# A change to a kernel

A Trainium2 kernel in raw Bass. Each change is traced through the code before it is run; then its result is given, and at the end why.

## The inputs

From the reference program:

~~~python
kernel_name = 'mk_xattn_ffn_d2_seqx_r4_fa2ed1'
~~~

The reference program's inputs, by name, type and shape:

~~~text
x: float32 [4, 1024, 256]
ctx_768: float32 [4, 77, 192]
mask_BxS2_bk0: bool [4, 77]
mask_BxS2_bf1: bool [4, 77]
L0_xattn_ln_x_g: float32 [192]
L0_xattn_ln_x_b: float32 [192]
L0_xattn_ln_l_g: float32 [256]
L0_xattn_ln_l_b: float32 [256]
L0_xattn_qn_g: float32 [64]
L0_xattn_kn_g: float32 [64]
L0_xattn_Wq: float32 [256, 256]
L0_xattn_Wkv: float32 [512, 192]
L0_xattn_Wlkv: float32 [512, 256]
L0_xattn_Wo: float32 [256, 256]
L0_xattn_bo: float32 [256]
L0_ffn_router_w: float32 [8, 256]
L0_ffn_w1: float32 [8, 1024, 256]
L0_ffn_b1: float32 [8, 1024]
L0_ffn_w2: float32 [8, 256, 1024]
L0_ffn_b2: float32 [8, 256]
L1_xattn_Wq: float32 [256, 256]
L1_xattn_Wk: float32 [192, 256]
L1_xattn_Wv: float32 [192, 256]
L1_xattn_Wo: float32 [256, 256]
L1_ffn_gate_w: float32 [256, 8]
L1_ffn_w1: float32 [8, 256, 512]
L1_ffn_w2: float32 [8, 256, 512]
L1_ffn_w3: float32 [8, 512, 256]
~~~

## The kernel

This version passes the check below. Parts that the changes do not touch are left out, as marked.

~~~python
from contextlib import ExitStack
import concourse.bass as bass
from concourse import mybir
F32 = mybir.dt.float32
F16 = mybir.dt.float16
I32 = mybir.dt.int32
U32 = mybir.dt.uint32
U8 = mybir.dt.uint8
ALU = mybir.AluOpType
ACT = mybir.ActivationFunctionType
AX = mybir.AxisListType
P = 128
B = 4
S = 1024
T = B * S // P
TB = S // P
D = 256
# ... lines 18 to 27 left out
E = 8
F0, F1 = 1024, 512
WS = 64.0
class Names:
    pass
class Mem:
    def __init__(self, nc, stack):
        self.nc, self.stack, self.own = nc, stack, []
    def sb(self, name, shape, dt=F32):
        return self.stack.enter_context(self.nc.sbuf_tensor(name, shape, dt))
    def ps(self, name, shape, dt=F32):
        return self.stack.enter_context(self.nc.psum_tensor(name, shape, dt))
    def sem(self, name):
        handle = self.nc.alloc_semaphore(name=name)
        self.own.append(handle)
        return handle
# ... lines 44 to 61 left out
    g.expert = mem.sb("expert", [1, NT], I32)
    g.slot_token = mem.sb("slot_token", [P, BLOCKS], U32)
    g.slot_weight = mem.sb("slot_weight", [P, BLOCKS])
# ... lines 65 to 74 left out
def attention0_inputs(nc, g, a):
    with ExitStack() as st:
# ... lines 77 to 100 left out
        own = m.sb("own", [P, 8])
# ... lines 102 to 110 left out
        hi_done, kt_done, kt_ev = m.sem("c_hi"), m.sem("c_ktd"), m.sem("c_ktev")
# ... lines 112 to 116 left out
        def _(sp):
# ... lines 118 to 131 left out
        def _(act):
# ... lines 133 to 151 left out
            act.activation(lnT[:, 0], tr[:, 2, 0:B * M].rearrange("p (b m) -> p b m", b=B), ACT.Identity,
                           bias=bx[:, 0:1], scale=gx[:, 0:1]).then_inc(ev, 1)
# ... lines 154 to 173 left out
        def _(pool):
# ... lines 175 to 198 left out
        def _(dve):
# ... lines 200 to 262 left out
        def _(pe):
# ... lines 264 to 308 left out
def summarise(dve, g, run, t0, t1, twice):
    seen = 7 * (run - 1)
    tmp, ve = g.stat_tmp[:, :, t0:t1], g.stat_ve[:, t0:t1]
    stats, steps = g.stats[:, t0:t1, :], g.stat_steps
# ... lines 313 to 326 left out
def attention0(nc, g, a):
# ... lines 328 to 331 left out
    EACH = TB * B // E
    with ExitStack() as st:
# ... lines 334 to 341 left out
        hl = m.sb("hl0", [P, 2, 2, 2 * H0, HD0], F16)
# ... lines 343 to 350 left out
        raw = m.sb("w_raw0", [P, 2, PIECE])
        split = m.sb("w_split0", [P, 2, 2, PIECE], F16)
# ... lines 353 to 362 left out
        py = hi[:, 1, :].rearrange("p (c d) -> p c d", c=2)
# ... lines 364 to 367 left out
        hi_done, lo_done, t3_done, e3_done = m.sem("l_hi"), m.sem("l_lo"), m.sem("l_t3"), m.sem("l_e3")
# ... lines 369 to 372 left out
        w_ld, w_kept = ([m.sem(f"a_{n}{i}") for i in range(2)] for n in ("w_ld", "w_kept"))
        w_hi, w_lo = m.sem("a_w_hi"), m.sem("a_w_lo")
# ... lines 375 to 378 left out
        def _(sp):
# ... lines 380 to 388 left out
            def fetch(j):
                src, first = g.pieces[0][j % EACH]
                fetched = src(j // EACH)
                sp.dma_start(raw[:, j % 2:j % 2 + 1, :].rearrange("p o (k n) -> p (o k) n", k=fetched.shape[1]), fetched
                             ).then_inc(w_ld[j % 2], 16)
# ... lines 394 to 427 left out
        def _(pe):
# ... lines 429 to 462 left out
            def scores(b, n):
                u, k = divmod(n, KT)
                half, pair = divmod(u, 2)
# ... lines 466 to 512 left out
            def body(b, more):
                first = b * TB
                pipeline([(lambda l: turn_z(first, l), 0, 2), (lambda l: project(first, l), 1, 2),
                          (lambda l: turn_parts(first, l), 4, 0), (lambda l: l >= TB - 2 and scores(b, l - TB + 2), 3, 0)])
                for n in range(STEPS):
                    if n % 2 == 0:
                        if n:
                            scores(b, n + 1)
                        if n + 2 < STEPS:
                            scores(b, n + 2)
                    values(b, n)
                    u, k = divmod(n, KT)
                    if u > 0 and k == 1:
                        denominators(b, u - 1)
                    if u == 2 and k == 6:
                        output(b, 0)
                if more:
                    turn_z(first + TB, 0)
                denominators(b, UNITS - 1)
                if more:
                    turn_z(first + TB, 1)
                    pe.wait_ge(o_done, UNITS * b + UNITS - 1)
                    project(first + TB, 0)
                output(b, 1)
                if more:
                    project(first + TB, 1)
                pe.wait_ge(x_done, UNITS * b + UNITS)
# ... lines 540 to 545 left out
        def _(act):
            def gain_and_shift(first, l):
# ... lines 548 to 551 left out
                for k in range(2):
                    last = act.activation(lnT[:, i, k, :], zT[:, k, :], ACT.Identity, bias=bl[:, k:k + 1],
                                          scale=gl[:, k:k + 1])
# ... lines 555 to 562 left out
            def high(first, l):
                t, i = first + l, l % 2
                act.wait_ge(n_done, t + 1)
                if l >= 2:
                    act.wait_ge(t3_done, t - 1)
                act.copy(hl[:, i, 0], qk[:, i]).then_inc(hi_done, 1)
# ... lines 569 to 572 left out
            def weight_high(b, q):
                act.wait_ge(w_ld[q % 2], 16 * (TB // 2) * b + 16 * (q // 2) + 16)
                act.wait_ge(w_kept[q % 2], 16 * (TB // 2) * b + 16 * (q // 2) + 16)
                act.mul(split[:, q % 2, 0, :], raw[:, q % 2, :], WS).then_inc(w_hi, 1)
            def exponentials(b, n):
# ... lines 578 to 588 left out
                bias = g.shift[:, B:B + 1] if k < TB else cshift[:]
                act.activation(pr[0:r, n % 4], sc[0:r, n % 2], ACT.Exp, bias=bias).then_inc(e_done, 1)
# ... lines 591 to 595 left out
            def body(b, more):
                first = b * TB
                pipeline([(lambda l: high(first, l), 3, 0), (lambda l: gain_and_shift(first, l), 0, 2),
                          (lambda l: squares(first, l), 1, 2), (lambda l: parts_out(first, l), 4, 0),
                          (lambda l: l % 2 and weight_high(b, l // 2), 1, 0),
                          (lambda l: l >= TB - 2 and exponentials(b, l - TB + 2), 4, 0)])
                for n in range(2, STEPS):
                    exponentials(b, n)
                if more:
                    head(first + TB)
# ... lines 606 to 621 left out
        def _(pool):
# ... lines 623 to 628 left out
            with pool.Fori(0, B) as b:
                pool.wait_ge(mm_done, b * TB + 1)
                pool.tensor_copy(cshift[:], g.shift[0:M, bass.ds(b, 1)]).then_inc(vc_done, 1)
                pool.tensor_copy(kT[:, :, :, S:S + M], g.kctx[:, :, bass.ds(2 * b, 2), 0:M]).then_inc(vc_done, 1)
                pool.tensor_copy(v[0:M, TB, :], g.vctx[:, bass.ds(b, 1), :].rearrange("p o d -> p (o d)")).then_inc(vc_done, 1)
# ... lines 634 to 638 left out
        def _(dve):
            def center(first, l):
# ... lines 641 to 643 left out
                dve.tensor_scalar(z[:, i:i + 1, :], g.x[:, bass.ds(t, 1), :], g.mean[:, bass.ds(t, 1)],
                                  g.rstd[:, bass.ds(t, 1)], ALU.subtract, ALU.mult).then_inc(z_done, 1)
# ... lines 646 to 652 left out
            def norm(first, l):
                t, i = first + l, l % 2
                dve.wait_ge(rn_done, t + 1)
                if l >= 2:
                    dve.wait_ge(hi_done, t - 1)
# ... lines 658 to 664 left out
            def low(first, l):
                t, i = first + l, l % 2
                dve.wait_ge(hi_done, t + 1)
                dve.tensor_tensor(hl[:, i, 1], qk[:, i], hl[:, i, 0], ALU.subtract).then_inc(lo_done, 1)
            def normalise(b, u):
                half, pair = divmod(u, 2)
# ... lines 671 to 686 left out
            def weight_low(b, q):
                dve.wait_ge(w_hi, TB * b + q + 1)
                dve.scalar_tensor_tensor(split[:, q % 2, 1, :], raw[:, q % 2, :], WS, split[:, q % 2, 0, :],
                                         ALU.mult, ALU.subtract).then_inc(w_lo, 1)
            def body(b, more):
                first = b * TB
                pipeline([(lambda l: center(first, l), -1, 2), (lambda l: low(first, l), 3, 0),
                          (lambda l: norm(first, l), 2, 0), (lambda l: sums(first, l), 1, 0), (lambda l: l % 2 and weight_low(b, l // 2), 1, 0)])
                if not more:
                    dve.wait_ge(st_done, LAST)
                    summarise(dve, g, 2, 0, LAST, False)
                for n in range(STEPS):
                    u, k = divmod(n, KT)
                    sum_up(dve, b, n)
                    if u > 0 and k == 2:
                        normalise(b, u - 1)
                    if k == 6:
                        weight_low(b, 4 + u)
                    if u == 2 and k == 7:
                        residual(b, 0)
                if more:
                    center(first + TB, 0)
                    center(first + TB, 1)
                normalise(b, UNITS - 1)
                residual(b, 1)
            center(0, 0)
            center(0, 1)
            batches(dve, body)
            dve.wait_ge(st_done, T)
def hold(eng, g, sem, value):
    eng.wait_ge(sem, value)
    eng.wait_ge(g.consts, 4)
C = 2
BLOCKS = (2 * B * S + E * (P - 1)) // P
PAIRS = (2 * B * S // P - E) // C
# ... lines 722 to 727 stand in the diff
def bring_home(eng, g, layer, e):
    if e > 0:
        eng.wait_ge(g.w_home[layer], 32 * e)
    first = 0
    for home in g.homes:
        n = home.shape[3]
        eng.dma_start(home[:, :, e, :], g.parts[layer][:, :, e, first:first + n]).then_inc(g.w_home[layer], 16)
        first += n
def route(nc, g, layer):
# ... lines 737 to 740 left out
    with ExitStack() as st:
        m = Mem(nc, st)
        nm = g.name
        z = m.sb(nm("z"), [P, R, D])
        parts = g.x[:].bitcast(F16)
# ... lines 746 to 748 left out
        zTs = m.sb(nm("zTs"), [P, 2, 2, P])
# ... lines 750 to 752 left out
        tiles = m.sb(nm("tiles"), [P, NT, E])
        after, ecol, odd_col = m.sb(nm("after"), [P, NT, E]), m.sb(nm("ecol"), [P, NT]), m.sb(nm("odd_col"), [P, NT])
        lanes = m.sb(nm("lanes"), [P, P])
        blocks = m.sb(nm("blocks"), [P, BLOCKS])
# ... lines 757 to 762 left out
        slot, lane, place, block_of, low8, token, share = (m.sb(nm(f"s{i}"), [P, 2, T]) for i in range(7))
# ... lines 764 to 768 left out
        pz = [m.ps(nm(f"pz{i}"), [P, 4, P]) for i in range(2)]
# ... lines 770 to 773 left out
        z_done, hi_done, lo_done = m.sem(nm("z_")), m.sem(nm("hi")), m.sem(nm("lo"))
# ... lines 775 to 784 left out
        def _(sp):
            def store(b):
                sp.wait_ge(lo_done, TB * (b + 1))
                sp.dma_start(g.zrows[b * S:(b + 1) * S, :].rearrange("(t p) d -> p t d", p=P),
                             parts[:, b * TB:(b + 1) * TB, :]).then_inc(stored, 16)
# ... lines 790 to 797 left out
        def _(pool):
# ... lines 799 to 810 left out
        def _(pe):
# ... lines 812 to 846 left out
        def _(act):
            def copy_out(t):
# ... lines 849 to 851 left out
                act.copy(zTs[:, t % 2], pz[t % 2][:, 0:2, :]).then_inc(ev, 1)
            def token_high(t):
                if t % TB == 0:
                    act.wait_ge(g.x_home, 16 * (B * layer + t // TB + 1))
                act.copy(parts[:, t, 0:D], z[:, t % R, :]).then_inc(hi_done, 1)
# ... lines 857 to 869 left out
            for n in range(0, SETS, 2):
                if n:
                    act.wait_ge(lane_act, n // 2)
                for w in range(WAYS):
                    c = n * WAYS + w
                    last = act.activation(apart[:, w, :], lanes[:], ACT.Abs,
                                          bias=lane[:].rearrange("p k t -> p (k t)")[:, c:c + 1])
# ... lines 877 to 880 left out
                act.activation(lane_hot[0][:], apart[:], ACT.Relu, bias=g.ones[:, 0:1], scale=-1.0).then_inc(lane_act, 1)
# ... lines 882 to 886 left out
        def _(dve):
            def center(t):
                if t >= R:
                    dve.wait_ge(t_done, t - R + 1)
                dve.tensor_scalar(z[:, t % R, :], g.x[:, t, :], g.mean[:, t:t + 1], g.rstd[:, t:t + 1],
                                  ALU.subtract, ALU.mult).then_inc(z_done, 1)
            def token_low(t):
                dve.wait_ge(hi_done, t + 1)
                dve.tensor_tensor(parts[:, t, D:2 * D], z[:, t % R, :], parts[:, t, 0:D], ALU.subtract
                                  ).then_inc(lo_done, 1)
# ... lines 897 to 901 left out
            def choose(b):
# ... lines 903 to 921 left out
                dve.tensor_tensor(sm[:, ts], m1[:, ts], m0[:, ts], ALU.subtract).then_inc(shifted, 1)
# ... lines 923 to 933 left out
            for t in range(T):
                token_low(t)
                if t + R < T:
                    dve.wait_ge(lo_done, t + 1)
# ... lines 938 to 986 left out
            def same_block(n):
# ... lines 988 to 991 left out
                if n % 2:
                    dve.tensor_tensor(lane_hot[1][:], per_lane(lanes, P), per_column(place, n, P), ALU.is_equal
                                      ).then_inc(lane_dve, 1)
            same_block(0)
            for i in range(SETS):
                hot = block_hot[i % 2]
                dve.wait_ge(same_done, i + 1)
                dve.tensor_tensor(hot[:, :, 1, :], hot[:, :, 0, :], per_column(share, i, BLOCKS), ALU.mult
# ... lines 1000 to 1006 left out
            step(dve.tensor_tensor(after[:], tiles[:], over_t(odd_end[:], NT), ALU.is_ge))
            step(dve.tensor_reduce(odd_col[:], after[:], AX.X, ALU.add))
            step(dve.tensor_scalar(odd_col[:], odd_col[:], float(E - 1), None, ALU.min))
            step(dve.tensor_tensor(tiles[:], tiles[:], over_t(pair_end[:], NT), ALU.is_ge))
            step(dve.tensor_reduce(ecol[:], tiles[:], AX.X, ALU.add))
            step(dve.scalar_tensor_tensor(ecol[:], ecol[:], float(E), ecol[:], ALU.is_lt, ALU.mult))
            step(dve.tensor_tensor(ecol[:], ecol[:], odd_col[:], ALU.add))
            step(dve.tensor_copy(g.expert[:], ecol[0:1, :]))
            dve.wait_ge(inv_done, COLS)
            step(dve.tensor_tensor(g.slot_token[:], pinv[:, 0:BLOCKS], spare[:, 0:BLOCKS], ALU.add))
            step(dve.tensor_copy(g.slot_weight[:], pinv[:, BLOCKS:2 * BLOCKS]))
# ... lines 1018 to 1028 stand in the diff
        zt = m.sb(nm("zt"), [P, 2, C, 2 * D], F16)
        zTs = m.sb(nm("zTt"), [P, 2, 4, C * P], F16)
        h32 = m.sb(nm("h32"), [P, 2, C * C * P])
        gt = m.sb(nm("g32"), [P, 2, C * C * P]) if layer else None
        hh = m.sb(nm("hh"), [P, 2, NF, C * P], F16)
        hl = m.sb(nm("hl"), [P, 2, NF, C * P], F16)
        ysb = m.sb(nm("ysb"), [P, 2, C, D])
        if layer == 0:
# ... lines 1037 to 1050 stand in the diff
            w_hi, w_lo = m.sem("x_w_hi"), m.sem("x_w_lo")
        g_done = m.sem_if(layer == 1, nm("gd"))
        up_done, act_done = m.sem(nm("up")), m.sem(nm("act"))
        hi_done, lo_done, dn_done, yev = m.sem(nm("hid")), m.sem(nm("lod")), m.sem(nm("dn")), m.sem(nm("yev"))
# ... lines 1055 to 1111 stand in the diff
                gather(i)
            for i in range(NT):
                if i + 3 < NT:
# ... lines 1115 to 1174 stand in the diff
            e = {i: expert_of(pe, i) for i in range(2)}
            turn(0)
            turn(1)
            up(0, e[0])
            for i in range(NT):
                if i + 1 < NT:
# ... lines 1181 to 1335 stand in the diff
    LAG = 4
    SLOT = 4
    C = 4
    SUMMARY = TB + LAG + 3
    with ExitStack() as st:
        m = Mem(nc, st)
        z = m.sb("z1", [P, 2, D])
        zT = m.sb("zT1", [P, 2, P])
        qT = m.sb("qT1", [P, 2, P])
# ... lines 1345 to 1356 left out
        psc = m.ps("psc1", [P, C, 512])
        pt = m.ps("pt1", [M, 2, 4, P])
        front = m.ps("front1", [P, 4, P])
        back = m.ps("back1", [P, 512])
        z_done, t_done, zT_ev, q_done, q_ev = (m.sem("b_" + n) for n in ("z", "t", "zTev", "q", "qev"))
        s_done, add_done, max_done, sub_done, e_done = (m.sem("b_" + n) for n in ("s", "add", "max", "sub", "e"))
        sum_done, r_done, n_done = (m.sem("b_" + n) for n in ("sum", "r", "n"))
# ... lines 1364 to 1367 left out
        ld = [m.sem(f"b_ld{i}") for i in range(2)]
# ... lines 1369 to 1371 left out
        def steps(eng, body):
            head = LAG + 1
            for c in range(-3, head):
                body(0, 0, c, lambda x: 0 <= x)
            with eng.Fori(0, B - 2) as n:
                for r in range(TB):
                    body(n * TB, n, head + r, lambda x: True)
            for c in range(head, 2 * TB + LAG + 2):
                body((B - 2) * TB, B - 2, c, lambda x: x < 2 * TB)
        @block.sync
        def _(sp):
            src = g.rows[0][0:B * S, :].rearrange("(t p) d -> p t d", p=P)
            for r in range(2):
                sp.dma_start(g.x[:, r:r + 1, :], src[:, r:r + 1, :]).then_inc(ld[r], 16)
            with sp.Fori(1, T // 2) as n:
                for r in range(2):
                    sp.wait_ge(ld[r], 16 * n)
                    sp.dma_start(g.x[:, bass.ds(2 * n + r, 1), :], src[:, bass.ds(2 * n + r, 1), :]).then_inc(ld[r], 16)
            for r in range(2):
                sp.wait_ge(ld[r], 16 * (T // 2))
# ... lines 1392 to 1397 left out
        def _(pe):
# ... lines 1399 to 1402 left out
            def body(base, b0, c, live):
# ... lines 1404 to 1468 left out
        def _(act):
            act.dma_start(at.wq[:], a["Wq1"].rearrange("(k p) n -> p k n", p=P)).then_inc(ld_q, 16)
            act.dma_start(at.k[:], g.second[0]).then_inc(ld_k, 16)
            act.dma_start(at.bias[:], g.second[2]).then_inc(ld_k, 16)
            act.dma_start(at.v[:], g.second[1]).then_inc(ld_v, 16)
            act.dma_start(at.wo[:], a["Wo1"].rearrange("(k p) n -> p k n", p=P)).then_inc(ld_o, 16)
            def body(base, b0, c, live):
                if live(c) and c % TB == 0:
                    if c > 0:
                        act.wait_ge(s_done, base + c)
                    else:
                        act.wait_ge(ld_k, 32)
                    act.copy(keys[:].rearrange("p (n h) o m -> p n h o m", n=1),
                             at.k[:, bass.ds(b0 + c // TB, 1)]).then_inc(k_done, 1)
                if live(c):
                    t = base + c
                    act.wait_ge(t_done, t + 1)
                    act.copy(zT[:], front[:, 0:2, :]).then_inc(zT_ev, 1)
                d = c - LAG
                if live(d):
                    t = base + d
                    for n in range(4):
                        act.wait_ge(pt_done, 4 * t + n + 1)
                        act.copy(pT[:, d % 2, 4 * n:4 * n + 4, :], pt[:, n % 2]).then_inc(pt_ev, 1)
                if live(c):
                    t = base + c
                    act.wait_ge(q_done, t + 1)
                    act.copy(qT[:], front[:, 2:4, :]).then_inc(q_ev, 1)
                if live(d):
                    act.wait_ge(o_done, base + d + 1)
                    act.copy(oT[:].rearrange("p n t -> p (n t)"), back[:, 0:2 * P]).then_inc(o_ev, 1)
                if live(d + 1) and (d + 1) % TB == 0:
                    if d + 1 == 0:
                        act.wait_ge(ld_v, 16)
                    act.copy(v[:].rearrange("p (o h) d -> p o h d", o=1), at.v[:, bass.ds(b0 + (d + 1) // TB, 1)]
                             ).then_inc(v_done, 1)
                if live(c - 2):
                    i, t = (c - 2) % SLOT, base + c - 2
                    act.wait_ge(sub_done, t + 1)
                    act.activation(s[:, i], s[:, i], ACT.Exp).then_inc(e_done, 1)
# ... lines 1509 to 1512 left out
        def _(pool):
            def body(base, b0, c, live):
                if c == SUMMARY:
                    roots(pool, g, 4, 0, LAST)
                if live(c + 1):
                    i = (c + 1) % R
                    pool.wait_ge(ve_done, base + c + 2)
                    pool.tensor_tensor(rstd[:, i:i + 1], ve[:, i:i + 1], g.neghalf[:, 0:1], ALU.pow).then_inc(root_done, 1)
                d = c - LAG
                if live(c - 3):
                    i = (c - 3) % SLOT
                    pool.wait_ge(r_done, base + c - 2)
                    pool.tensor_tensor(s[:, i], s[:, i], per_key(rs[:, i, :]), ALU.mult).then_inc(n_done, 1)
                if live(c - 1):
                    i = (c - 1) % SLOT
                    pool.wait_ge(max_done, base + c)
                    pool.tensor_tensor(s[:, i], s[:, i], per_key(mx[:, i, :]), ALU.subtract).then_inc(sub_done, 1)
            steps(pool, body)
        @block.vector
        def _(dve):
            def center(base, c):
# ... lines 1534 to 1538 left out
                dve.tensor_scalar(z[:, c % 2:c % 2 + 1, :], g.x[:, bass.ds(t, 1), :], mv[:, i, 0:1],
                                  rstd[:, i:i + 1], ALU.subtract, ALU.mult).then_inc(z_done, 1)
# ... lines 1541 to 1547 left out
            def tile_stats(base, b0, c):
                t = base + c
                dve.wait_ge(ld[c % 2], 16 * (TB // 2) * b0 + 16 * (c // 2) + 16)
                dve.wait_ge(g.consts, 4)
                dve.bn_stats(stats[:, c % R, :], g.x[:, bass.ds(t, 1), :]).then_inc(seen, 1)
            def body(base, b0, c, live):
# ... lines 1554 to 1568 left out
                if live(d):
# ... lines 1570 to 1574 left out
                    dve.bn_stats(g.stats[:, bass.ds(t, 1), :], xt).then_inc(st_done, 1)
# ... lines 1576 to 1621 left out
def program(nc, a, out):
# ... lines 1623 to 1627 left out
    g.rows = [nc.dram_tensor("token_rows", [B * S + SPARE, D], F32, kind="Internal").ap(), out]
    g.spare = [r[B * S:B * S + SPARE, :] for r in g.rows]
    g.parts = [nc.dram_tensor(f"weight_parts{i}", [P, 2, E, n], F16, kind="Internal").ap()
# ... lines 1631 to 1635 left out
    g.pieces = [[(rows_of(a["w1T"], 0, 1), 0), (rows_of(a["w1T"], 1, 1), PIECE),
                 (rows_of(a["w2T"], 0, 4), 2 * PIECE), (rows_of(a["w2T"], 4, 4), 3 * PIECE)],
                [(rows_of(a["u1"], 0, 2), 0), (rows_of(a["u2"], 0, 2), PIECE), (rows_of(a["u3"], 0, 4), 2 * PIECE)]]
    with ExitStack() as whole:
        mem = Mem(nc, whole)
        setup(nc, mem, g)
        with ExitStack() as st:
# ... lines 1643 to 1646 left out
            g.kctx = m.sb("kctx", [P, 2, 2 * B, MP], F16)
# ... lines 1648 to 1651 left out
            g.bl = m.sb("bl", [P, 2])
            g.bo = m.sb("bo_row", [P, D])
            g.wo = m.sb("wo0", [P, 2, D])
            attention0_inputs(nc, g, a)
            attention0(nc, g, a)
        wA = mem.sb("weights_a", [P, 2, E, 2 * F0], F16)
        def block_of(w, part, e, offset, n):
            return w[:, part, bass.ds(e, 1), offset:offset + n].rearrange("p o n -> p (o n)")
        with ExitStack() as st:
# ... lines 1661 to 1667 stand in the diff
            m = Mem(nc, st)
            at = Names()
            at.k = m.sb("kbd", [P, B, 2, 2, M])
            at.v = m.sb("vpad", [M, B, H1, 32])
            at.bias = m.sb("bias1", [P, B, M])
            at.wq = m.sb("wq1", [P, 2, D])
            at.wo = m.sb("wo1", [P, 2, D])
            attention1(nc, g, a, at)
        g.phase = "e1_"
        with ExitStack() as st:
# ... lines 1678 to 1684 stand in the diff
    import concourse.bacc as bacc
    from concourse.bass_utils import run_bass_kernel_spmd
    nc = bacc.Bacc("TRN2", target_bir_lowering=False, num_devices=1)
    arrays = {f"in_{name}": array for name, array in host_arrays(inputs).items()}
    views = {name[3:]: nc.dram_tensor(name, array.shape, mybir.dt.from_np(array.dtype), kind="ExternalInput").ap()
             for name, array in arrays.items()}
    out = nc.dram_tensor("out_dram", (B * S + SPARE, D), F32, kind="ExternalOutput").ap()
    program(nc, views, out)
    return run_bass_kernel_spmd(nc, [arrays], core_ids=[0]).results[0]["out_dram"][:B * S].reshape(B, S, D)
~~~

## The check

Each version is built for the chip and then run in the instruction-level simulator with its race detector on. The run must end, and the outputs must be finite and agree with the reference within bounds. A version can fail by a data race, a semaphore race, a deadlock, NaN or inf, wrong values, a read of memory that it has not written, or a refusal by the build. The simulator fills memory that was never written with NaN and refuses most reads of bytes that still belong to an earlier tile.

## Change 1, to the kernel above

~~~diff
--- before.py
+++ after.py
@@ -722,6 +722,7 @@
 NT = PAIRS + BLOCKS - C * PAIRS
 PIECE = 1024
 SPARE = C * P
+SINGLES_FROM = 2 * PAIRS - NT
 AHEAD = 5
 AFTER = 2
 LAST = (B - 1) * TB
@@ -1018,11 +1019,27 @@
 def experts(nc, g, a, layer):
     F = F0 if layer == 0 else F1
     NF = F // P
-    UB = 2
-    HB = UB if layer == 0 else 1
     KINDS = 3
-    SPLIT = 1 + KINDS * E // 2
+    PIECES = KINDS * E
+    FIRST_PIECE = 2
     WATCHED = 8
+    single = [i > SINGLES_FROM and (i - SINGLES_FROM) % 2 == 1 for i in range(NT)]
+    cols = [1 if one else C for one in single]
+    per = [4 if one else 2 for one in single]
+    alone = [sum(single[:i]) for i in range(NT)]
+    column = [C * PAIRS + alone[i] if single[i] else C * (i - alone[i]) for i in range(NT)]
+    blocks = [sum(cols[:i]) for i in range(NT + 1)]
+    landed = [16 * sum(cols[i % 2:i + 1:2]) for i in range(NT)]
+    def bank_of(i, q):
+        return 2 * q if layer and single[i] else q
+    def read_out(i, q):
+        return blocks[i] + q % cols[i] + 1 if layer else 2 * blocks[i] + q + 1
+    def bank_free(i, q):
+        return next((read_out(j, p) for j in reversed(range(i)) for p in range(2 * cols[j]) if bank_of(j, p) == bank_of(i, q)), 0)
+    def out_of(i, c):
+        return 1 if single[i] else c
+    def out_free(i, c):
+        return next((blocks[j] + d + 1 for j in reversed(range(i)) for d in range(cols[j]) if out_of(j, d) == out_of(i, c)), 0)
     with ExitStack() as st:
         m = Mem(nc, st)
         nm = g.name
@@ -1037,14 +1054,16 @@
             b1 = m.sb(nm("b1"), [P, E, NF])
             b2 = m.sb(nm("b2"), [P, E, D])
         pz = [m.ps(nm(f"pzt{i}"), [P, 4, C * P], F16) for i in range(2)]
-        ph = m.ps(nm("ph"), [P, C * UB, C * C * P])
+        ph = m.ps(nm("ph"), [P, 4, C * C * P])
         py = [m.ps(nm(f"pyt{i}"), [P, 2, D]) for i in range(C)]
         ld = [m.sem(nm(f"zld{i}")) for i in range(2)]
         sto = [m.sem(nm(f"yst{i}")) for i in range(2)]
         t_done, zev = m.sem(nm("tt")), m.sem(nm("zev"))
         ybias = m.sem_if(layer == 0, nm("yb"))
+        flat = g.x[:].rearrange("p t d -> p (t d)")
+        own_w = flat[:, 4 * PIECE:8 * PIECE].bitcast(F16).rearrange("p (s o n) -> p s o n", s=2, o=2)
+        own_ld = [m.sem(nm(f"own_w{i}")) for i in range(2)]
         if layer == 0:
-            flat = g.x[:].rearrange("p t d -> p (t d)")
             raw = flat[:, 0:2 * PIECE].rearrange("p (s n) -> p s n", s=2)
             split = flat[:, 2 * PIECE:4 * PIECE].bitcast(F16).rearrange("p (s o n) -> p s o n", s=2, o=2)
             w_ld, w_kept = ([m.sem(f"x_{n}{i}") for i in range(2)] for n in ("w_ld", "w_kept"))
@@ -1055,57 +1074,68 @@
         recycle(nc, g, m)
         block = st.enter_context(nc.Block())
         up_w, down_w = g.up_w, g.down_w
-        def extent(i):
-            if i < PAIRS:
-                return C * i, C, 2
-            return i + PAIRS, 1, 4
-        def place(x, per):
-            return x.rearrange("p (f t) -> p f t", f=per)
-        def landed(i):
-            return 16 * C * (i // 2) if i < PAIRS else 16 * (i // 2 + PAIRS // 2)
         def expert_of(eng, i):
-            return eng.value_load(g.expert[0:1, bass.ds(i, 1)], min_val=0, max_val=E - 1)
+            n = PAIRS + alone[i] if single[i] else i - alone[i]
+            return eng.value_load(g.expert[0:1, n:n + 1], min_val=0, max_val=E - 1)
+        def units(i):
+            return range(2 * cols[i]) if layer == 0 else range(cols[i])
+        def hidden(x, q):
+            return x[:, q % 2]
+        def parted(x, i):
+            return x.rearrange("p (f t) -> p f t", f=per[i])
+        def finished(i):
+            return blocks[i - 1] if i >= 1 else 0
         @block.sync
         def _(sp):
+            def fetch_own(i):
+                k = alone[i]
+                if k >= 2:
+                    sp.wait_ge(up_done, 2 * blocks[i - 3])
+                e = expert_of(sp, i)
+                sp.dma_start(own_w[:, k % 2], g.parts[layer][:, :, bass.ds(e, 1), 0:2 * F0].rearrange("p w o n -> p w (o n)")
+                             ).then_inc(own_ld[k % 2], 16)
+            def fetch(j):
+                fetched = g.pieces[1][j % KINDS][0](j // KINDS)
+                sp.dma_start(raw[:, j % 2:j % 2 + 1, :].rearrange("p o (k n) -> p (o k) n", k=fetched.shape[1]), fetched
+                             ).then_inc(w_ld[j % 2], 16)
             if layer == 0:
                 sp.dma_start(b1[:], a["b1"]).then_inc(w_kept[0], 16)
                 sp.dma_start(b2[:], a["b2"].partition_broadcast(P)).then_inc(w_kept[1], 16)
             for e in range(AHEAD, E):
                 bring_home(sp, g, layer, e)
             if layer == 0:
-                def fetch(j):
-                    fetched = g.pieces[1][j % KINDS][0](j // KINDS)
-                    sp.dma_start(raw[:, j % 2:j % 2 + 1, :].rearrange("p o (k n) -> p (o k) n", k=fetched.shape[1]), fetched
-                                 ).then_inc(w_ld[j % 2], 16)
                 fetch(0)
                 fetch(1)
-                for j in range(KINDS * E):
+            for i in range(NT):
+                j = i - FIRST_PIECE
+                if layer == 0 and 0 <= j < PIECES:
                     first = g.pieces[1][j % KINDS][1]
                     sp.wait_ge(w_lo, j + 1)
                     sp.dma_start(g.parts[1][:, :, j // KINDS, first:first + PIECE], split[:, j % 2]
                                  ).then_inc(w_kept[j % 2], 16)
-                    if j + 2 < KINDS * E:
+                    if j + 2 < PIECES:
                         fetch(j + 2)
+                if single[i]:
+                    fetch_own(i)
+            if layer == 0:
                 for i in range(2):
-                    sp.wait_ge(w_kept[i], 16 * (KINDS * E // 2 + 1))
+                    sp.wait_ge(w_kept[i], 16 * (PIECES // 2 + 1))
             sp.wait_ge(g.w_home[layer], 32 * E)
         @block.gpsimd
         def _(pool):
             def gather(i):
                 if i >= 2:
                     pool.wait_ge(t_done, i - 1)
-                b, cols, _ = extent(i)
-                for c in range(cols):
-                    at = bass.IndirectOffsetOnAxis(ap=g.slot_token[:, b + c:b + c + 1], axis=0)
+                for c in range(cols[i]):
+                    at = bass.IndirectOffsetOnAxis(ap=g.slot_token[:, column[i] + c:column[i] + c + 1], axis=0)
                     pool.indirect_dma_start(zt[:, i % 2, c, :], None, g.zrows, at).then_inc(ld[i % 2], 16)
             def add_rows(i):
                 s = i % 2
                 if i > 0:
-                    pool.wait_ge(sto[1 - s], landed(i - 1) + 16 * extent(i - 1)[1])
-                b, cols, _ = extent(i)
-                for c in range(cols):
-                    pool.wait_ge(yev, b + c + 1)
-                    at = bass.IndirectOffsetOnAxis(ap=g.slot_token[:, b + c:b + c + 1], axis=0)
+                    pool.wait_ge(sto[1 - s], landed[i - 1])
+                for c in range(cols[i]):
+                    pool.wait_ge(yev, blocks[i] + c + 1)
+                    at = bass.IndirectOffsetOnAxis(ap=g.slot_token[:, column[i] + c:column[i] + c + 1], axis=0)
                     pool.indirect_dma_start(g.rows[layer], at, ysb[:, s, c, :], None, compute_op=ALU.add
                                             ).then_inc(sto[s], 16)
             for i in range(3):
@@ -1115,60 +1145,54 @@
                     gather(i + 3)
                 add_rows(i)
             for i in (NT - 2, NT - 1):
-                pool.wait_ge(sto[i % 2], landed(i) + 16)
+                pool.wait_ge(sto[i % 2], landed[i])
         @block.tensor
         def _(pe):
             def turn(i):
                 s = i % 2
-                _, cols, _ = extent(i)
-                pe.wait_ge(ld[s], landed(i) + 16 * cols)
+                pe.wait_ge(ld[s], landed[i])
                 if i >= 2:
                     pe.wait_ge(zev, i - 1)
-                for c in range(cols):
+                for c in range(cols[i]):
                     for k in range(4):
                         last = pe.transpose(pz[s][:, k, c * P:(c + 1) * P], zt[:, s, c, k * P:(k + 1) * P], g.ident16[:])
                 last.then_inc(t_done, 1)
+            def weights_up(i, e, wp, k, f):
+                if not single[i]:
+                    return up_w(wp, e, k, f)
+                first = g.up_at(k, f)
+                return own_w[:, alone[i] % 2, wp, first:first + P]
             def up(i, e):
                 s = i % 2
-                b, cols, per = extent(i)
-                single = i >= PAIRS
+                if single[i]:
+                    pe.wait_ge(own_ld[alone[i] % 2], 16 * (alone[i] // 2 + 1))
                 if i < WATCHED:
                     pe.wait_ge(g.w_home[layer], e * 32 + 32)
                 elif i == WATCHED:
                     pe.wait_ge(g.w_home[layer], 32 * E)
                 pe.wait_ge(zev, i + 1)
-                for q in range(UB * cols):
-                    bank = UB * s + q if single else q
-                    if i > 0:
-                        if layer == 0:
-                            pe.wait_ge(act_done, UB * b + q - 3)
-                        elif not single:
-                            pe.wait_ge(act_done if q < UB else g_done, b - C + q % UB + 1)
-                        elif i < PAIRS + 2:
-                            pe.wait_ge(g_done if s else act_done, C * PAIRS)
-                        else:
-                            pe.wait_ge(g_done if q else act_done, b - 1)
-                    out = place(ph[:, bank], per)
-                    for f in range(per):
+                for q in range(2 * cols[i]):
+                    if bank_free(i, q):
+                        pe.wait_ge(act_done if layer == 0 or q < cols[i] else g_done, bank_free(i, q))
+                    out = parted(ph[:, bank_of(i, q)], i)
+                    for f in range(per[i]):
                         n = 0
                         for k in range(2):
                             for wp, zp in ((0, 0), (0, 1), (1, 0)):
-                                last = pe.matmul(out[:, f, :], up_w(wp, e, k, per * q + f), zTs[:, s, 2 * zp + k, 0:cols * P],
-                                                 start=(n == 0), stop=(n == 5))
+                                last = pe.matmul(out[:, f, :], weights_up(i, e, wp, k, per[i] * q + f),
+                                                 zTs[:, s, 2 * zp + k, 0:cols[i] * P], start=(n == 0), stop=(n == 5))
                                 n += 1
                     last.then_inc(up_done, 1)
             def down(i, c, e):
-                s = i % 2
-                b, cols, _ = extent(i)
                 if c == 0:
-                    pe.wait_ge(hi_done, HB * (b + cols))
-                    pe.wait_ge(lo_done, HB * (b + cols))
-                if i > 0:
-                    pe.wait_ge(yev, b + c - 1)
+                    pe.wait_ge(hi_done, len(units(i)) // cols[i] * blocks[i + 1])
+                    pe.wait_ge(lo_done, len(units(i)) // cols[i] * blocks[i + 1])
+                if out_free(i, c):
+                    pe.wait_ge(yev, out_free(i, c))
                 n = 0
                 for f in range(NF):
                     for wp, hp in ((0, hh), (0, hl), (1, hh)):
-                        last = pe.matmul(py[c if i < PAIRS else s][:, 0, :], hp[:, s, f, c * P:(c + 1) * P], down_w(wp, e, f),
+                        last = pe.matmul(py[out_of(i, c)][:, 0, :], hp[:, i % 2, f, c * P:(c + 1) * P], down_w(wp, e, f),
                                          start=(n == 0), stop=(n == 3 * NF - 1))
                         n += 1
                 last.then_inc(dn_done, 1)
@@ -1181,155 +1205,118 @@
                     up(i + 1, e[i + 1])
                 if i + 2 < NT:
                     turn(i + 2)
-                for c in range(extent(i)[1]):
-                    if c == extent(i)[1] - 1 and i + 2 < NT:
-                        e[i + 2] = expert_of(pe, i + 2)
+                for c in range(cols[i]):
+                    if c == 1:
+                        for n in range(i + 2, min(i + 4, NT)):
+                            if n not in e:
+                                e[n] = expert_of(pe, n)
                     down(i, c, e[i])
             if layer == 0:
                 pe.wait_ge(yev, BLOCKS)
                 for _ in range(24):
                     pe.matmul(ph[:, 0], g.ident16[:], zTs[:, 0, 0:2, :].rearrange("p k t -> p (k t)"),
                               start=True, stop=True)
-        def steps(eng, body):
-            body(0, 0, True)
-            body(1, 1, True)
-            for first, last in ((1, SPLIT), (SPLIT, PAIRS // 2)):
-                with eng.Fori(first, last) as n:
-                    body(2 * n, 0, False)
-                    if layer == 0 and first == 1:
-                        weight_high(eng, n, 0)
-                    body(2 * n + 1, 1, False)
-                    if layer == 0 and first == 1:
-                        weight_high(eng, n, 1)
-            for i in range(PAIRS, NT):
-                body(i, i % 2, False, True)
-        def weight_high(act, n, s):
-            act.wait_ge(w_ld[s], 16 * n)
-            hold(act, g, w_kept[s], 16 * n)
-            act.mul(split[:, s, 0, :], raw[:, s, :], WS).then_inc(w_hi, 1)
         @block.scalar
         def _(act):
+            def weight_high(j):
+                act.wait_ge(w_ld[j % 2], 16 * (j // 2 + 1))
+                act.wait_ge(w_kept[j % 2], 16 * (j // 2 + 1))
+                act.mul(split[:, j % 2, 0, :], raw[:, j % 2, :], WS).then_inc(w_hi, 1)
+            def activate(i, q, e):
+                n = len(units(i)) // cols[i] * blocks[i] + q
+                if n >= 2:
+                    act.wait_ge(g_done if layer else lo_done, n - 1)
+                act.wait_ge(up_done, 2 * blocks[i] + q + 1)
+                if layer == 0:
+                    for f in range(per[i]):
+                        last = act.activation(parted(hidden(h32, n), i)[:, f, :], parted(ph[:, bank_of(i, q)], i)[:, f, :],
+                                              ACT.Relu, bias=b1[:, bass.ds(e, 1), per[i] * q + f], scale=1.0 / WS)
+                else:
+                    last = act.activation(hidden(h32, n), ph[:, bank_of(i, q)], ACT.Silu, scale=1.0 / WS)
+                last.then_inc(act_done, 1)
+            def high(i, q):
+                n = len(units(i)) // cols[i] * blocks[i] + q
+                act.wait_ge(g_done if layer else act_done, n + 1)
+                if q == 0 and finished(i):
+                    act.wait_ge(dn_done, finished(i))
+                act.copy(hh[:, i % 2, per[i] * q:per[i] * q + per[i], 0:cols[i] * P],
+                         parted(hidden(gt if layer else h32, n), i)).then_inc(hi_done, 1)
             if layer == 0:
                 act.wait_ge(w_kept[0], 16)
-            def body(i, s, early, single=False):
-                b, cols, per = extent(i) if single else (C * i, C, 2)
-                if layer == 0:
-                    e = expert_of(act, i)
-                def units(q):
-                    slot = s if layer and single else q % 2
-                    bank = UB * s + q if single else q
-                    if not (early and s == 0 and q < 2):
-                        if layer == 0:
-                            act.wait_ge(lo_done, HB * b + q - 1)
-                        else:
-                            act.wait_ge(g_done, HB * b + q - 1)
-                    hold(act, g, up_done, UB * b + q + 1)
-                    if layer == 0:
-                        for f in range(per):
-                            last = act.activation(place(h32[:, slot], per)[:, f, :], place(ph[:, bank], per)[:, f, :],
-                                                  ACT.Relu, bias=b1[:, bass.ds(e, 1), per * q + f], scale=1.0 / WS)
-                    else:
-                        last = act.activation(h32[:, slot], ph[:, bank], ACT.Silu, scale=1.0 / WS)
-                    last.then_inc(act_done, 1)
-                def high(q):
-                    slot = s if layer and single else q % 2
-                    if layer == 0:
-                        act.wait_ge(act_done, HB * b + q + 1)
-                    else:
-                        act.wait_ge(g_done, HB * b + q + 1)
-                    if not early and q == 0:
-                        act.wait_ge(dn_done, extent(i - 1)[0] if single else C * i - C)
-                    src = gt if layer else h32
-                    act.copy(hh[:, s, per * q:per * q + per, 0:cols * P], place(src[:, slot], per)).then_inc(hi_done, 1)
-                units(0)
-                for q in range(1, HB * cols):
-                    units(q)
-                    high(q - 1)
-                high(HB * cols - 1)
-            steps(act, body)
+            for i in range(NT):
+                e = expert_of(act, i) if layer == 0 else None
+                activate(i, 0, e)
+                for q in units(i)[1:]:
+                    activate(i, q, e)
+                    high(i, q - 1)
+                high(i, units(i)[-1])
+                if layer == 0 and 0 <= i - FIRST_PIECE < PIECES:
+                    weight_high(i - FIRST_PIECE)
         @block.vector
         def _(dve):
-            def evacuate(i, s, early, single=False):
-                b, cols, _ = extent(i) if single else (C * i, C, 2)
+            def weight_low(j):
+                dve.wait_ge(w_hi, j + 1)
+                dve.scalar_tensor_tensor(split[:, j % 2, 1, :], raw[:, j % 2, :], WS, split[:, j % 2, 0, :],
+                                         ALU.mult, ALU.subtract).then_inc(w_lo, 1)
+            def evacuate(i):
                 dve.wait_ge(t_done, i + 1)
-                if not early:
-                    dve.wait_ge(up_done, UB * (extent(i - 1)[0] if single else C * i - C))
-                dve.tensor_copy(zTs[:, s, :, 0:cols * P], pz[s][:, :, 0:cols * P]).then_inc(zev, 1)
-            def gated(i, s, early, single=False):
-                b, cols, per = extent(i) if single else (C * i, C, 2)
-                if layer:
-                    for q in range(cols):
-                        slot = s if single else q
-                        bank = UB * s + 1 if single else UB + q
-                        if not (early and s == 0):
-                            dve.wait_ge(lo_done, b + q - 1)
-                        dve.wait_ge(act_done, b + q + 1)
-                        dve.wait_ge(up_done, UB * b + cols + q + 1)
-                        dve.scalar_tensor_tensor(gt[:, slot], ph[:, bank], 1.0 / WS, h32[:, slot], ALU.mult, ALU.mult
-                                                 ).then_inc(g_done, 1)
-            def lows(i, s, early, single=False):
-                b, cols, per = extent(i) if single else (C * i, C, 2)
-                if not early:
-                    dve.wait_ge(dn_done, extent(i - 1)[0] if single else C * i - C)
-                src = gt if layer else h32
-                for q in range(HB * cols):
-                    slot = s if layer and single else q % 2
-                    dve.wait_ge(hi_done, HB * b + q + 1)
-                    dve.tensor_tensor(hl[:, s, per * q:per * q + per, 0:cols * P], place(src[:, slot], per),
-                                      hh[:, s, per * q:per * q + per, 0:cols * P], ALU.subtract).then_inc(lo_done, 1)
-            def hidden_and_next(i, s, following, early, single=False, next_single=False):
-                gated(i, s, early, single)
+                if finished(i):
+                    dve.wait_ge(up_done, 2 * finished(i))
+                dve.tensor_copy(zTs[:, i % 2, :, 0:cols[i] * P], pz[i % 2][:, :, 0:cols[i] * P]).then_inc(zev, 1)
+            def gated(i, q):
+                n = blocks[i] + q
+                if n >= 2:
+                    dve.wait_ge(lo_done, n - 1)
+                dve.wait_ge(act_done, n + 1)
+                dve.wait_ge(up_done, 2 * blocks[i] + cols[i] + q + 1)
+                dve.scalar_tensor_tensor(hidden(gt, n), ph[:, bank_of(i, cols[i] + q)], 1.0 / WS, hidden(h32, n),
+                                         ALU.mult, ALU.mult).then_inc(g_done, 1)
+            def low(i, q):
+                n = len(units(i)) // cols[i] * blocks[i] + q
+                if q == 0 and finished(i):
+                    dve.wait_ge(dn_done, finished(i))
+                dve.wait_ge(hi_done, n + 1)
+                own = (slice(None), i % 2, slice(per[i] * q, per[i] * q + per[i]), slice(0, cols[i] * P))
+                dve.tensor_tensor(hl[own], parted(hidden(gt if layer else h32, n), i), hh[own], ALU.subtract
+                                  ).then_inc(lo_done, 1)
+            def result(i):
                 if layer == 0:
-                    lows(i, s, early, single)
-                if following:
-                    evacuate(i + 1, 1 - s, False, next_single)
-                if layer:
-                    lows(i, s, early, single)
-            def result(i, s, half, early, single=False):
-                b, cols, _ = extent(i) if single else (C * i, C, 2)
-                if layer == 0:
-                    if early:
+                    if i == 0:
                         dve.wait_ge(w_kept[1], 16)
                     e = expert_of(dve, i)
-                if not early:
-                    dve.wait_ge(sto[s], landed(i) if single else 16 * C * half)
-                for c in range(cols):
-                    share = g.slot_weight[:, bass.ds(b + c, 1)]
-                    y = py[s if single else c]
+                if i >= 2:
+                    dve.wait_ge(sto[i % 2], landed[i - 2])
+                for c in range(cols[i]):
+                    share = g.slot_weight[:, column[i] + c:column[i] + c + 1]
+                    y = py[out_of(i, c)]
+                    dve.wait_ge(dn_done, blocks[i] + c + 1)
                     if layer == 0:
-                        hold(dve, g, dn_done, b + c + 1)
-                        dve.scalar_tensor_tensor(ysb[:, s, c:c + 1, :], y[:, 0:1, :], 1.0 / WS,
+                        dve.scalar_tensor_tensor(ysb[:, i % 2, c:c + 1, :], y[:, 0:1, :], 1.0 / WS,
                                                  b2[:, bass.ds(e, 1), :], ALU.mult, ALU.add).then_inc(ybias, 1)
-                        dve.wait_ge(ybias, b + c + 1)
-                        dve.tensor_scalar(ysb[:, s, c, :], ysb[:, s, c, :], share, None, ALU.mult
+                        dve.wait_ge(ybias, blocks[i] + c + 1)
+                        dve.tensor_scalar(ysb[:, i % 2, c, :], ysb[:, i % 2, c, :], share, None, ALU.mult
                                           ).then_inc(yev, 1)
                     else:
-                        dve.wait_ge(dn_done, b + c + 1)
-                        dve.tensor_scalar(ysb[:, s, c, :], y[:, 0, :], share, 1.0 / WS,
+                        dve.tensor_scalar(ysb[:, i % 2, c, :], y[:, 0, :], share, 1.0 / WS,
                                           ALU.mult, ALU.mult).then_inc(yev, 1)
-            evacuate(0, 0, True)
-            evacuate(1, 1, True)
-            gated(0, 0, True)
-            lows(0, 0, True)
-            hidden_and_next(1, 1, True, True)
-            result(0, 0, 0, True)
-            hidden_and_next(2, 0, True, False)
-            result(1, 1, 0, True)
-            def weight_low(n, s):
-                dve.wait_ge(w_hi, 2 * n + s - 1)
-                dve.scalar_tensor_tensor(split[:, s, 1, :], raw[:, s, :], WS, split[:, s, 0, :],
-                                         ALU.mult, ALU.subtract).then_inc(w_lo, 1)
-            with dve.Fori(1, SPLIT) as n:
-                for s in range(2):
-                    i = 2 * n + s
-                    hidden_and_next(i + 1, 1 - s, True, False)
-                    result(i, s, n, False)
-                    if layer == 0:
-                        weight_low(n, s)
-            for i in range(2 * SPLIT, NT):
+            evacuate(0)
+            evacuate(1)
+            for i in range(-1, NT):
                 if i + 1 < NT:
-                    hidden_and_next(i + 1, (i + 1) % 2, i + 2 < NT, False, i + 1 >= PAIRS, i + 2 >= PAIRS)
-                result(i, i % 2, i // 2, False, i >= PAIRS)
+                    if layer:
+                        for q in units(i + 1):
+                            gated(i + 1, q)
+                    else:
+                        for q in units(i + 1)[:-1]:
+                            low(i + 1, q)
+                    if 2 <= i + 2 < NT:
+                        evacuate(i + 2)
+                    for q in units(i + 1) if layer else units(i + 1)[-1:]:
+                        low(i + 1, q)
+                if i >= 0:
+                    result(i)
+                    if layer == 0 and 0 <= i - FIRST_PIECE < PIECES:
+                        weight_low(i - FIRST_PIECE)
             dve.wait_ge(yev, BLOCKS)
 def attention1(nc, g, a, at):
     R = 4
@@ -1661,7 +1648,8 @@
             wB = Mem(nc, st).sb("weights_b", [P, 2, E, (F0 // P) * D], F16)
             g.homes = [wA, wB]
             route(nc, g, 0)
-            g.up_w = lambda part, e, k, f: block_of(wA, part, e, k * F0 + f * P, P)
+            g.up_at = lambda k, f: k * F0 + f * P
+            g.up_w = lambda part, e, k, f: block_of(wA, part, e, g.up_at(k, f), P)
             g.down_w = lambda part, e, f: block_of(wB, part, e, f * D, D)
             experts(nc, g, a, 0)
         with ExitStack() as st:
@@ -1678,7 +1666,8 @@
             w3 = Mem(nc, st).sb("weights_3", [P, 2, E, (F1 // P) * D], F16)
             g.homes = [wA, w3]
             route(nc, g, 1)
-            g.up_w = lambda part, e, k, f: block_of(wA, part, e, f // 4 * PIECE + k * F1 + f % 4 * P, P)
+            g.up_at = lambda k, f: f // 4 * PIECE + k * F1 + f % 4 * P
+            g.up_w = lambda part, e, k, f: block_of(wA, part, e, g.up_at(k, f), P)
             g.down_w = lambda part, e, f: block_of(w3, part, e, f * D, D)
             experts(nc, g, a, 1)
 def kernel(**inputs):
~~~

### Trace

**Step 1. The hunks.**
- Constants: `SINGLES_FROM = 2 * PAIRS - NT` is added.
- `experts` head: host lists `single`, `cols`, `per`, `alone`, `column`, `blocks`, `landed`, and helpers `bank_of`, `bank_free`, `out_of`, `out_free`.
- Buffers: `ph` is written as `[P, 4, 512]`. `own_w` is a view of `g.x`, and semaphores `own_ld[0..1]` are new.
- SP: `fetch_own` is new. Piece copies and own-weight fetches share one loop over tiles.
- Pool: `landed[i]`, `column[i]`.
- PE: `weights_up`, `own_ld` wait, `bank_free`, `out_free`, `py[out_of]`, expert loads at `c == 1`.
- ACT and DVE: all tiles unrolled, with `weight_high(i - 2)` and `weight_low(i - 2)` at the end of tiles 2 to 25 in layer 0.
- `program`: `g.up_at` is split out of `g.up_w`.

**Step 2. Counts.** BLOCKS = 9208 // 128 = 71. PAIRS = (64 - 8) // 2 = 28. NT = 28 + 71 - 56 = 43. SINGLES_FROM = 13. `single[i]` holds for i = 14, 16, ..., 42, which is 15 tiles, and 28 pairs remain. `column[14]` = 56, `column[15]` = 2 * 14 = 28, `column[42]` = 56 + 14 = 70, the last of 71. `blocks[14]` = 28, `blocks[15]` = 29, `blocks[43]` = 71. The tables agree with the slot layout.

**Step 3. PSUM.** `ph` takes 4 banks, as before with `C * UB` = 4. Each `pz` holds 4 * 256 * 2 = 2048 bytes, so two banks in all. Each `py` holds 2 * 256 * 4 = 2048 bytes, two more. The sum is 8 banks, which fits.

**Step 4. Can PE write a `ph` bank still being read?** In layer 0, tile 1, q = 0 finds j = 0, p = 0 and waits for `act_done` >= 1. For tile 15, q = 2, tile 14 used only banks 0 and 1, so the search reaches tile 13: 2 * 26 + 2 + 1 = 55. In layer 1 a single uses banks 0 and 2, and its q = 1 fails `q < cols[i]`, so it waits on `g_done`, the semaphore of that bank's reader. Each wait names the bank's last reader.

**Step 5. `py`.** Single 14 writes `py[1]`, last read for tile 13, c = 1. `out_free` gives blocks[13] + 2 = 28. `yev` follows the read of `y` in both layers, so no bank conflict arises here.

**Step 6. Hidden buffers.** Unit n writes `h32[:, n % 2]` after `lo_done` >= n - 1, so unit n - 2 has been subtracted. `hh` and `hl` of tile i wait for `dn_done` >= blocks[i - 1], all tiles through i - 2. `zTs` waits for `up_done` >= 2 * blocks[i - 1], the same extent. These close.

**Step 7. Is `own_w` in bounds and free?** `g.x` is 32 * 256 = 8192 floats per partition, and `own_w` takes 4096 to 8191. Bitcast, this is 8192 halves as 2 x 2 x 2048. `raw` and `split` end at 4096. `attention1` reloads all 32 tiles of `g.x` from `g.rows[0]`. Slot reuse waits for 2 * blocks[i - 3]; for i = 18 that covers tile 14, the slot's previous user. The bytes are safe. The tail of `route` that waits on `stored` is left out.

**Step 8. Do PE's expert values exist in time?** Tile 0 loads 2 and 3. Tile 13 loads 15 and 16, since c = 1 exists there. Tile 14 has only c = 0 and loads nothing, yet `up(15)` needs only e[15], already present. Tile 39 loads 41 and 42. No key is missing.

**Step 9. Weight pieces in layer 0, first trips.** `fetch(0)` and `fetch(1)` go out before the loop. ACT runs `weight_high(0)` after tile 2 on `w_ld[0]` >= 16 and `w_kept[0]` >= 16, the latter from `b1`. DVE runs `weight_low(0)` after `result(2)`. SP at i = 2 waits for `w_lo` >= 1, stores piece 0 and fetches piece 2. Tiles 2 to 13 need no own weights, so pieces 0 to 11 proceed and `w_lo` reaches 12.

**Step 10. First single, layer 0: can SP deliver tile 14's weights?** At i = 14, j = 12 < PIECES = 24. SP first executes `sp.wait_ge(w_lo, j + 1)`, hence `w_lo` >= 13. Only after it, in program order, comes `if single[i]: fetch_own(i)`.

Who makes the thirteenth increment? Only `weight_low(12)`. DVE issues it at i = 14, after `result(14)`. That function waits for `dn_done` >= blocks[14] + 1 = 29. The twenty-ninth `dn_done` comes from `down(14, 0, e)`.

PE reaches `down(14)` only after `up(14)`, issued in its iteration i = 13. `up(14)` begins with `pe.wait_ge(own_ld[0], 16 * (0 // 2 + 1))`, i.e. 16. The only increment of `own_ld[0]` up to that point is `fetch_own(14)`, which stands behind SP's wait.

**Step 11. Is there any other way round?** `weight_low(12)` also needs `w_hi` >= 13. ACT issues `weight_high(12)` only after `activate(14, ...)`, which waits for `up_done` >= 2 * 28 + 1 = 57, again from `up(14)`. So the cycle closes twice: SP on DVE, DVE on PE (and on ACT, itself on PE), PE on SP. No fetch is hoisted; `fetch_own` is called nowhere else. No run-time value enters the condition, so every schedule meets it.

**Step 12. Remaining places.** `landed[14]` = 16 * (7 * 2 + 1) = 240, which matches seven even pairs and one single on `ld[0]` and `sto[0]`. Pool waits for `landed[i - 1]` on the other slot before adding rows. In layer 1 no `w_lo` wait applies, so its own fetches would flow. `parts[layer]` sliced 0:2048 matches the width of `wA`, the first home. Matmul operands are fp16 SBUF slices of 128 columns, legal as before.

**Step 13. Weighing.** The buffer and bank waits traced for layer 0 before tile 14 hold, so no race is expected first. The certain fault is the cycle in layer 0 at tile 14: PE waits on `own_ld[0]` >= 16, SP on `w_lo` >= 13, DVE on tile 14's output. The forecast is a deadlock in the first experts phase.

Verdict before the run: it deadlocks (chance of passing: 3 in 100).

### Result

The version deadlocked.

~~~text
DeadlockException: Deadlock detected!
simulate(): machine quiescent with 6 timeline(s) still parked — deadlock:
  Core 0: DVE waits for ACT, ACT waits for PE, PE waits for SP, SP waits for DVE.
  The program has branches, so an instruction said to be still to come may never run.
  Core 0: DVE is stuck at I-22063 (TensorTensor, kernel.py:1280): e0_hid (Sem150) is 56 and must be >= 57. ACT I-19336 (TensorCopy, kernel.py:1242) would add 1, but comes 18 instructions after I-42180, where ACT is stuck; 85 more instructions would add to it.
  Core 0: ACT is stuck at I-42180 (FusedRegOps, just before kernel.py:1232): e0_up (Sem148) is 56 and must be >= 57. PE I-10301 (Matmult, kernel.py:1182) would add 1, but comes 24 instructions after I-10277, where PE is stuck; 85 more instructions would add to it.
  Core 0: PE is stuck at I-10277 (EventSemaphore, just before kernel.py:1182): e0_own_w0 (Sem140) is 0 and must be >= 16. SP I-4600 (DMACopy, kernel.py:1095) would add 16, but comes 8 instructions after I-4582, where SP is stuck; 7 more instructions would add to it.
  Core 0: SP is stuck at I-4582 (DMACopy, kernel.py:1114): x_w_lo (Sem147) is 11 and must be >= 12. DVE I-22094 (TensorScalarPtr, kernel.py:1259) would add 1, but comes 13 instructions after I-22063, where DVE is stuck; 12 more instructions would add to it.
  Core 0: PL is stuck at I-5076 (RegisterMove, just before kernel.py:1139): e0_yev (Sem153) is 26 and must be >= 27. DVE I-22088 (TensorScalarPtr, kernel.py:1297) would add 1, but comes 10 instructions after I-22063, where DVE is stuck; 44 more instructions would add to it.
~~~

## Trying a fix

Step 10 names the cycle; SP stops one tile earlier: at i = 13, `x_w_lo` is 11, needing 12. DVE's `low(14, 0)` (`e0_hid` 56, needing 57) precedes `weight_low(11)`. Thus `fetch_own(14)` must precede that wait; fetching two tiles ahead satisfies `e0_own_w0` >= 16.

~~~diff
--- before.py
+++ after.py
@@ -1108,4 +1108,6 @@
                 fetch(1)
             for i in range(NT):
+                if i + 2 < NT and single[i + 2]:
+                    fetch_own(i + 2)
                 j = i - FIRST_PIECE
                 if layer == 0 and 0 <= j < PIECES:
@@ -1116,6 +1118,4 @@
                     if j + 2 < PIECES:
                         fetch(j + 2)
-                if single[i]:
-                    fetch_own(i)
             if layer == 0:
                 for i in range(2):
~~~

Tile 14's fetch now goes out at SP's i = 12, before the waits for `w_lo` >= 11 and 12. All fifteen singles are still fetched once, the last at i = 40. For tile i + 2 the slot wait is `2 * blocks[i - 1]`, up to tile i - 2, which needs no later SP work. Layer 1 and the left-out end of `route` have not run under this change, so a race over `g.x` remains the main risk. Chance of passing: 83 in 100.

The patched version passed the check.

The pass confirms that fetching two tiles ahead breaks the cycle, which is in layer 0 alone, since layer 1 has no `w_lo` wait; the patched version was not run on a chip. It cures the fault and keeps the shared loop. "must precede that wait" is too strong: with `weight_low(i - FIRST_PIECE)` moved before `low(i + 1, q)`, a fetch at the start of SP's own iteration would do, by the waits shown (not run). "have not run" is false of `route(nc, g, 0)`, which precedes layer 0's experts.

## Why change 1 failed

A wait on an in-order stream holds back everything behind it, so a fetch must not stand behind a wait whose progress needs the fetched data. This rule comes from the code's own waits.

Before the change, the singles took their weights from the resident copies through `up_w`. SP issued the last of those with `bring_home`, ahead of the piece loop, so none of PE's own waits was for a DMA that stood behind a `w_lo` wait.

A chip would hang too (not run): the Trainium skill's hang page lists an unsatisfiable set of semaphore waits as a cause.

The trace in hindsight. The forecast was right; step 10 decided it, by finding `fetch_own` behind the `w_lo` wait. The cycle was placed one SP iteration late.
- Step 9, "`w_lo` reaches 12": it stops at 11, because `low(14, 0)` precedes `weight_low(11)` on DVE.
- Steps 10 and 13, "`w_lo` >= 13": the blocked wait is >= 12, at i = 13 with j = 11. SP never reaches i = 14.
- Step 10 names `weight_low(12)` as the missing increment; the first one missing is `weight_low(11)`. It also has DVE wait for `dn_done` in `result(14)`; DVE stops earlier, on ACT's `hi_done` in `low(14, 0)`.
- Step 11 brings in ACT through `w_hi` >= 13. `weight_low(11)` needs only 12, and `weight_high(11)` comes before `activate(14, 0)`; ACT enters the cycle through `hi_done`.
- Step 8, "Tile 13 loads 15 and 16": the loop skips keys already in `e`, and tile 12 has loaded 15, so tile 13 loads only 16. Its conclusion that no key is missing stands.
- Step 6, "after `lo_done` >= n - 1": for `h32` this holds in layer 0 only; layer 1 waits on `g_done`.
- Step 12, "slices of 128 columns": this holds for the stationary operands. The moving operand has 256 columns in `up` for a pair (`0:cols[i] * P`) and in every `down` (`down_w`, D columns). The matmuls stay legal.

The counts 56 and 57 confirm tile 14 as the first single. The failing version never reached layer 1's experts; the patched version ran them and passed.

To carry over. When a fetch is merged into an ordered loop behind a wait on another engine's progress, check whether that progress needs the fetched data, and count with the consumer's look-ahead: here DVE works on tile i + 1 before it finishes tile i.
